# A change to a kernel

A Trainium2 kernel in raw Bass. Each change is traced through the code before it is run; then its result is given, and at the end why.

## The inputs

The reference program's inputs, by name, type and shape:

~~~text
x: float32 [8, 112, 512]
ctx_2048: float32 [8, 375, 512]
L0_attn_W_K: float32 [16, 128, 512]
L0_attn_W_Q: float32 [16, 128, 512]
L0_attn_W_V: float32 [16, 128, 512]
L0_attn_W_O: float32 [512, 2048]
L0_xattn_Wq: float32 [512, 512]
L0_xattn_Wk: float32 [512, 512]
L0_xattn_Wv: float32 [512, 512]
L0_ffn_gate_w: float32 [8, 512]
L0_ffn_expert_gate: float32 [8, 352, 512]
L0_ffn_expert_up: float32 [8, 352, 512]
L0_ffn_expert_down: float32 [8, 512, 352]
L0_ffn_shared_gate: float32 [704, 512]
L0_ffn_shared_up: float32 [704, 512]
L0_ffn_shared_down: float32 [512, 704]
~~~

## The kernel

This version passes the check below. Parts that the changes do not touch are left out, as marked.

~~~python
from contextlib import ExitStack
import concourse.bass as bass
from concourse import mybir
F32 = mybir.dt.float32
F32R = mybir.dt.float32r
U32 = mybir.dt.uint32
ALU = mybir.AluOpType
ACT = mybir.ActivationFunctionType
X = mybir.AxisListType.X
NB, T, D, NT = 8, 112, 512, 896
HT = NT // 2
KC = 4
NH, DH = 16, 128
M, MC, MS = 375, 3, 125
XH = 16
VW = 34
NE, NI, NCH = 8, 352, 28
class Queue:
    def __init__(self, name, sem):
        self.name, self.sem, self.n, self.ops, self.met = name, sem, 0, [], {}
    def needs(self, *tokens):
        for t in tokens:
# ... lines 23 to 28 left out
            if self.met.get(key, 0) < value:
                self.met[key] = value
                self.ops.append(("wait", sem, value))
    def __call__(self, fn, *tokens, inc=True):
        self.needs(*tokens)
        if inc:
            self.n += 1
            self.ops.append(("do", fn, self.sem))
            return (self.name, self.sem, self.n)
        self.ops.append(("do", fn, None))
        return None
    def load(self, fn, lane, *tokens):
        self.needs(*tokens)
        lane[2] += 16
        self.ops.append(("dma", fn, lane[1]))
        return (lane[0], lane[1], lane[2])
    def last(self):
        return (self.name, self.sem, self.n) if self.n else None
# ... lines 47 to 56 left out
def decoder_layer(nc, x_d, ctx_d, wqk_d, wv_d, wo_d, wqx_d, wkv_d, gw_d, moe_d, ident_d, mask_d, iota_d, out_d):
    stack = ExitStack()
    with stack:
        place = [nc.sbuf_base + 63 & ~63]
        top = nc.sbuf_usable_end & ~31
        def sb(name, shape, dt):
            n = 4
            for s in shape[1:]:
                n *= s
            t = nc.alloc_sbuf_tensor_at(name, shape, dt, offset=place[0])
            place[0] += n + 31 & ~31
            assert place[0] <= top, (name, place[0], top)
            return t
        banks = [stack.enter_context(nc.psum_tensor(f"bank{i}", [128, 512], F32)) for i in range(8)]
        def queue(name):
            return Queue(name, stack.enter_context(nc.semaphore("q_" + name)))
        pe, act, dve, pool, sp = (queue(n) for n in ("pe", "act", "dve", "pool", "sp"))
        def lane(name):
            return [name, stack.enter_context(nc.semaphore("d_" + name)), 0]
        def mm(out, w, m, start, stop, *needs, inc=False):
            return pe(lambda e: e.matmul(out, w, m, start=start, stop=stop), *needs, inc=inc)
        def mm3(out, w, m, first, last, *needs, inc=False):
            mm(out, w[0], m[0], first, False, *needs)
            mm(out, w[1], m[0], False, False)
            return mm(out, w[0], m[1], False, last, inc=inc)
        def tr(out, in_, idn, *needs, inc=False):
            return pe(lambda e: e.transpose(out, in_, idn), *needs, inc=inc)
        def copy_act(out, in_, *needs):
            return act(lambda e: e.activation(out, in_, ACT.Copy), *needs)
        def copy_dve(out, in_, *needs):
            return dve(lambda e: e.tensor_copy(out, in_), *needs)
        def tt(q, out, a, b, op, *needs):
            return q(lambda e: e.tensor_tensor(out, a, b, op), *needs)
        def split(out, src, *needs, lo=None):
            th = copy_act(out[0], src, *needs)
            return tt(lo or dve, out[1], src, out[0].bitcast(F32), ALU.subtract, th)
        def pair(name, shape):
            return sb(name + "_hi", shape, F32R), sb(name + "_lo", shape, F32R)
        def at(p, *idx):
            return p[0].__getitem__(idx), p[1].__getitem__(idx)
        ident = sb("ident", [128, 128], F32)
        xs = sb("xs", [T, NB, D], F32)
        xT = pair("xT", [128, KC, NT])
# ... lines 100 to 106 left out
        base = place[0]
        act(lambda e: e.preload_act_table_set("natural_log_exp_and_others"), inc=False)
        def rsqrt_start(y, v, t, *free):
            t = act(lambda e: e.activation(y, v, ACT.Ln), t, *free)
            return act(lambda e: e.activation(y, y, ACT.Exp, scale=-0.5), t)
        def rsqrt_end(y, v, tmp, t, *free):
            t = dve(lambda e: e.scalar_tensor_tensor(tmp, y, -0.5, y, ALU.mult, ALU.mult), t, *free)
            t = tt(dve, tmp, tmp, v, ALU.mult, t)
            return dve(lambda e: e.scalar_tensor_tensor(y, tmp, 1.5, y, ALU.add, ALU.mult), t)
# ... lines 116 to 119 left out
        n_xn = [0]
        def ln_stats(rows, j, R, *needs):
            t = dve(lambda e: e.bn_stats(st[0:R, j, :], rows), *needs)
            t = dve(lambda e: e.bn_aggr(mv[0:R, j, :], st[0:R, j, :]), t)
            t = dve(lambda e: e.tensor_scalar(ve[0:R, j:j + 1], mv[0:R, j, 1:2], 1e-5, None, ALU.add), t)
            return rsqrt_start(rstd[0:R, j:j + 1], ve[0:R, j:j + 1], t)
        def ln_apply(rows, j, R, t_rstd, bank, free, x_free, at0):
            i, r = n_xn[0] % xn_use[0], n_rt[0] % 2
            n_xn[0] += 1
            n_rt[0] += 1
            t = rt_free[r] = rsqrt_end(rstd[0:R, j:j + 1], ve[0:R, j:j + 1], rt[r][0:R, 0:1], t_rstd, rt_free[r])
            t = dve(lambda e: e.tensor_scalar(xn[i][0:R, :], rows, mv[0:R, j, 0:1], rstd[0:R, j:j + 1],
                                              ALU.subtract, ALU.mult), t, xn_free[i])
            for k in range(KC):
                tp = tr(bank[:, k * R:(k + 1) * R], xn[i][0:R, k * 128:(k + 1) * 128], ident[0:R, 0:R],
                        t, t_id, free, inc=k == KC - 1)
            xn_free[i] = tp
            return split(at(xT, slice(None), slice(None), slice(at0, at0 + R)),
                         bank[:, 0:KC * R].rearrange("p (k t) -> p k t", k=KC), tp, x_free)
        NA = 7
        xa = sb("xa", [128, NA, D], F32)
        mask = sb("mask", [T, T], F32)
        xn.append(sb("xn1", [128, D], F32))
        wqk_f = [sb(f"wqk_f{i}", [128, KC, 256], F32) for i in range(2)]
        wqk = [pair(f"wqk{i}", [128, KC, 256]) for i in range(2)]
        wv_f = sb("wv_f", [128, KC, 256], F32)
        wv = pair("wv", [128, KC, 256])
        wo_f = sb("wo_f", [128, 2, D], F32)
        wo = pair("wo", [128, 2, D])
        qk = [sb(f"qk{i}", [128, 2, NT], F32) for i in range(2)]
        vv = [sb(f"vv{i}", [T, NB, 256], F32) for i in range(2)]
        sm = [sb(f"sm{i}", [T, 4, T], F32) for i in range(2)]
        pp = [sb(f"pp{i}", [T, 4, T], F32) for i in range(2)]
# ... lines 153 to 157 left out
        end_a = place[0]
        ctx = [pair(f"ctx{i}", [128, KC, MS]) for i in range(2)]
        start_p = place[0]
        assert start_p <= top - 32768
        place[0] = top - 32768
        wkv = pair("wkv", [128, KC, 2, D])
        l_x = [lane(f"x{i}") for i in range(NA)]
        l_c, l_m = lane("ident"), lane("mask")
        l_wqk = [lane("wqk0"), lane("wqk1")]
        l_wv, l_wo, l_wx = lane("wv"), lane("wo"), lane("wx")
        wqk_stage = [None, None]
        wv_stage = wo_stage = None
        PJ, SB_, TB = banks[0:4], banks[4:6], banks[6:8]
        pj_free, s_free, tb_free = [None] * 4, [None] * 2, [None] * 2
        n_pj = [0]
        def pj_next():
            i = n_pj[0] % 4
            n_pj[0] += 1
            return i
        ISQ = 1.0 / float(DH) ** 0.5
        def prep_wqk(h, free):
            i = h % 2
            t = sp.load(lambda e: e.dma_start(wqk_f[i][:, :, :], wqk_d[h]), l_wqk[i], wqk_stage[i])
            t = split(at(wqk[i], slice(None)), wqk_f[i][:, :, :], t, free, lo=pool)
            wqk_stage[i] = t
            return t
        def prep_wv(p, free):
            nonlocal wv_stage
            t = sp.load(lambda e: e.dma_start(wv_f[:, :, :], wv_d[p]), l_wv, wv_stage)
            wv_stage = split(at(wv, slice(None)), wv_f[:, :, :], t, free, lo=pool)
            return wv_stage
        def prep_wo(p, free):
            nonlocal wo_stage
            t = sp.load(lambda e: e.dma_start(wo_f[:, :, :], wo_d[p]), l_wo, wo_stage)
            wo_stage = split(at(wo, slice(None)), wo_f[:, :, :], t, free, lo=pool)
            return wo_stage
        t_wqk = [None] * NH
        t_pj = [None] * NH
# ... lines 196 to 198 left out
        for j in range(4):
            t_x.append(sp.load(lambda e, j=j: e.dma_start(xa[:, j, :], x_d[j]), l_x[j]))
            if j == 0:
                t_id = sp.load(lambda e: e.dma_start(ident[:, :], ident_d), l_c)
        t_xT = [None] * NA
        t_rs = {}
        def norm_first(j):
            tb_free[j % 2] = t_xT[j] = ln_apply(xa[:, j, :], j, 128, t_rs[j], TB[j % 2], tb_free[j % 2], None, 128 * j)
        t_wqk[0] = prep_wqk(0, None)
        for j in range(4, NA):
            t_x.append(sp.load(lambda e, j=j: e.dma_start(xa[:, j, :], x_d[j]), l_x[j]))
        t_wvp = prep_wv(0, None)
        for j in range(NA):
            t_rs[j] = ln_stats(xa[:, j, :], j, 128, t_x[j])
            if j >= 1:
                norm_first(j - 1)
# ... lines 215 to 234 left out
        t_v = [None] * (NH // 2)
        def project_v(p):
            t_done = []
            for b in range(0, NB, 2):
                i = pj_next()
                for c in range(2):
                    for k in range(KC):
                        t = mm3(PJ[i][0:T, c * 256:c * 256 + 256],
                                at(xT, slice(None), k, slice((b + c) * T, (b + c + 1) * T)),
                                at(wv, slice(None), k, slice(None)), k == 0, k == KC - 1,
                                t_wvp, t_xT, pj_free[i], inc=k == KC - 1)
                f = copy_act if b % 4 else copy_dve
                pj_free[i] = f(vv[p % 2][:, b:b + 2, :], PJ[i][0:T, :].rearrange("p (c n) -> p c n", c=2), t,
                               t_av[2 * p - 3] if p >= 2 else None)
                t_done.append(pj_free[i])
            t_v[p] = t_done
            return t
# ... lines 252 to 271 left out
        def normalise(h):
            for g in range(2):
                t = dve(lambda e, g=g: e.reciprocal(rc[g][:, :], rs[g][:, :]), t_sm[g])
                t_pn[g] = tt(dve, pp[g][:, :, :], pp[g][:, :, :],
                             rc[g][:, :].unsqueeze(2).to_broadcast([T, 4, T]), ALU.mult, t)
# ... lines 277 to 287 left out
        def weighted_v(h):
            nonlocal t_z
            o = (h % 2) * 128
            t_done = [t_z]
            for g in range(2):
                i = pj_next()
                for c in range(4):
                    t = mm(PJ[i][:, c * T:(c + 1) * T], vv[h // 2 % 2][:, 4 * g + c, o:o + 128],
                           pt[g][:, c * T:(c + 1) * T], True, True, t_pt[g], t_v[h // 2], pj_free[i], inc=c == 3)
                pj_free[i] = split(at(zT, slice(None), h % 2, slice(g * HT, g * HT + HT)), PJ[i][:, 0:HT], t, t_wo_pe)
            t_av[h] = t
            t_z = pj_free[i]
# ... lines 300 to 309 left out
        t_wkv = []
        def prep_wkv(k, stage):
            t = sp.load(lambda e: e.dma_start(wv_f[:, :, :].rearrange("p a n -> p (a n)"),
                                              wkv_d[:, k * 1024:(k + 1) * 1024]), l_wx, stage)
            t_wkv.append(split(at(wkv, slice(None), k), wv_f[:, :, :].rearrange("p (a b) n -> p a (b n)", a=2),
                               t, lo=pool))
        l_cx = [lane("cx0"), lane("cx1")]
        t_ctx = {}
# ... lines 318 to 321 left out
        for h in range(NH):
# ... lines 323 to 330 left out
            transpose_p(h)
            if h + 1 < NH:
                scores(h + 1)
            weighted_v(h)
            if h + 1 < NH:
                normalise(h + 1)
            if h == NH - 1:
                prep_wkv(3, t_wkv[-1])
                for m in range(2):
                    f = wo_f[:, :, :].rearrange("p a n -> p (a n)")[:, m * 512:m * 512 + 500]
                    t = sp.load(lambda e, f=f, m=m: e.dma_start(f, ctx_d[0, m].rearrange("p a n -> p (a n)")),
                                l_cx[m], wo_stage)
                    t_ctx[0, m] = split(at(ctx[m], slice(None)), f.rearrange("p (a n) -> p a n", a=KC), t, lo=pool)
            if h % 2:
                if h + 1 < NH:
                    t_vpe = project_v(h // 2 + 1)
                project_o(h // 2)
                if h + 1 < NH:
                    t_wop = prep_wo(h // 2 + 1, t_wo_pe)
        l_r = [lane(f"r{b}") for b in range(NB)]
        t_rows = []
        for b in range(NB):
# ... lines 353 to 360 left out
        done_a = [q.last() for q in (pe, act, dve, pool)]
        xn_use[0] = 1
        NU = 2 * NB
        place[0] = start_p
        def sbl(name, shape, dt):
            n = 4
            for s in shape[1:]:
                n *= s
            n = n + 31 & ~31
            for region in regions:
                if region[0] + n <= region[1]:
                    t = nc.alloc_sbuf_tensor_at(name, shape, dt, offset=region[0])
                    region[0] += n
                    return t
            raise AssertionError((name, regions))
        regions = [[base, base + NA * D * 4]]
        ep = []
        for i in range(4):
            ep.append((sbl(f"ep{i}_hi", [MS, 4 * T], F32R), sbl(f"ep{i}_lo", [MS, 4 * T], F32R)))
        regions = [[base + NA * D * 4, end_a], [start_p, top - 32768]]
        def pairl(name, shape):
            return sbl(name + "_hi", shape, F32R), sbl(name + "_lo", shape, F32R)
        kT = [sbl(f"kT{i}", [128, 8, M], F32R) for i in range(2)]
        qT = [sbl(f"qT{i}", [128, 8, 2, T], F32R) for i in range(2)]
        wqx = pairl("wqx", [128, KC, D])
        vb = [sbl(f"vb{i}", [MS, MC, XH, VW], F32R) for i in range(2)]
        kk = [sbl(f"kk{i}", [MS, XH, 4, 16], F32R) for i in range(2)]
        ctx += [pairl(f"ctx{i}", [128, KC, MS]) for i in (2, 3)]
        ctx_f = [sbl(f"ctx_f{i}", [128, KC, MS], F32) for i in range(2)]
        wx_f = sbl("wx_f", [128, 256], F32)
        ee = [sbl(f"ee{i}", [MS, 4 * T], F32) for i in range(2)]
        ep += [pairl(f"ep{i}", [MS, 4 * T]) for i in (4, 5)]
        oo = [sbl(f"oo{i}", [VW, 4 * T], F32) for i in range(2)]
        sq = [sbl(f"sq{i}", [MS, 256], F32) for i in range(2)]
        kn = [sbl(f"kn{i}", [MS, 256], F32) for i in range(2)]
        ss = [sbl(f"ss{i}", [MS, XH], F32) for i in range(2)]
        rr = [sbl(f"rr{i}", [MS, XH], F32) for i in range(2)]
        rq = [sbl(f"rq{i}", [MS, XH], F32) for i in range(2)]
        zz = sbl("zz", [T, 4, 16], F32)
        zc = sbl("zc", [T, 4], F32)
        gw_f = sbl("gw_f", [128, KC, NE], F32)
        gw = pairl("gw", [128, KC, NE])
# ... lines 403 to 405 left out
        ix8 = sbl("ix8", [T, 8], U32)
        ixf = sbl("ixf", [T, 8], F32)
        w2 = sbl("w2", [T, 2], F32)
        cm0 = sbl("cm0", [T, NE], F32)
        cm1 = sbl("cm1", [T, NE], F32)
        comb = sbl("comb", [T, NB, NE], F32)
        iot = sbl("iot", [T, NE], F32)
        t_wqx = []
        t = None
        for k in range(2 * KC):
            t = sp.load(lambda e, k=k: e.dma_start(wx_f[:, :], wqx_d[:, k * 256:(k + 1) * 256]), l_wx, done_a, t)
            t = split(at(wqx, slice(None), k // 2, slice(k % 2 * 256, k % 2 * 256 + 256)), wx_f[:, :], t, done_a, lo=pool)
        t_wqx = t
        t_one = None
        for i in range(2):
            pool(lambda e, i=i: e.memset(vb[i][:, :, :, 32:33].bitcast(F32), 1.0), done_a)
            t_one = pool(lambda e, i=i: e.memset(vb[i][:, :, :, 33:34].bitcast(F32), 0.0), done_a)
        t_zero = [dve(lambda e, i=i: e.memset(qT[i][:, :, :, :].bitcast(F32), 0.0), done_a) for i in range(2)]
        KB, SX, AB, TX = banks[0:2], banks[2:5], banks[5], banks[6:8]
        kb_free, sx_free, tx_free = pj_free[0:2], [pj_free[2], pj_free[3], s_free[0]], list(tb_free)
        ab_free = s_free[1]
        n_kb, n_sx, n_tx, n_ep = [0], [0], [0], [0]
        def turn(c, n):
            i = c[0] % n
            c[0] += 1
            return i
        ctx_stage = [done_a, done_a]
        ctx_use = [None, None, done_a, done_a]
        def load_ctx(b, m):
            n = b * MC + m
            if b >= NB:
                return
            i, j = n % 2, n % 4
            t = sp.load(lambda e: e.dma_start(ctx_f[i][:, :, :], ctx_d[b, m]), l_cx[i], ctx_stage[i])
            ctx_stage[i] = t_ctx[b, m] = split(at(ctx[j], slice(None)), ctx_f[i][:, :, :], t, ctx_use[j], lo=pool)
        vb_free, kT_free, qT_free = [done_a] * 2, [done_a] * 2, [done_a] * 2
        sq_free, kn_free, kk_free = [done_a] * 2, [done_a] * 2, [done_a] * 2
        t_kT, t_qT, t_vb = [None] * NU, [None] * NU, [None] * NU
        rows = {}
        n_row = [0]
        def rms(i, src, R, t):
            t_sq = t = act(lambda e: e.activation(sq[i][0:R, :], src, ACT.Square), t, sq_free[i])
            t = dve(lambda e: e.tensor_reduce(ss[i][0:R, :], sq[i][0:R, :].rearrange("p (h d) -> p h d", d=16),
                                              X, ALU.add), t, kn_free[i])
            sq_free[i] = t
            return t_sq, dve(lambda e: e.tensor_scalar(ss[i][0:R, :], ss[i][0:R, :], 1.0 / 16, 1e-6, ALU.mult, ALU.add), t)
        def kv_rows(u, m):
            if u >= NU:
                return
            b, hf = u // 2, u % 2
            j = (b * MC + m) % 4
            i = turn(n_kb, 2)
            for k in range(KC):
                t = mm3(KB[i][0:MS, :], at(ctx[j], slice(None), k, slice(None)),
                        at(wkv, slice(None), k, hf, slice(None)), k == 0, k == KC - 1,
                        t_ctx[b, m], t_wkv, kb_free[i], inc=k == KC - 1)
            ctx_use[j] = t
            r = turn(n_row, 2)
            src = KB[i][0:MS, 0:256]
            t_sq, t_r = rms(r, src, MS, t)
            v = KB[i][0:MS, 256:512].rearrange("p (h d) -> p h d", d=16)
            vh, vl = vb[u % 2][:, m, :, 0:16], vb[u % 2][:, m, :, 16:32]
            t = copy_act(vh, v, t, vb_free[u % 2], t_one)
            t_r = rsqrt_start(rr[r][0:MS, :], ss[r][0:MS, :], t_r)
            t_vb[u] = tt(dve, vl, v, vh.bitcast(F32), ALU.subtract, t, vb_free[u % 2])
            rows[u, m] = (i, r, src, MS, [t_sq, t_r, t_vb[u]])
            if hf and m < 2:
                load_ctx(b + 1, m + 1)
            if hf and m == 2:
                load_ctx(b + 2, 0)
        def q_rows(u):
            if u >= NU:
                return
            b, hf = u // 2, u % 2
            i = turn(n_kb, 2)
            for k in range(KC):
                t = mm3(KB[i][0:T, 0:256], at(xT, slice(None), k, slice(b * T, (b + 1) * T)),
                        at(wqx, slice(None), k, slice(hf * 256, hf * 256 + 256)), k == 0, k == KC - 1,
                        t_xT2[b], t_wqx, kb_free[i], inc=k == KC - 1)
            t_q_pe[b] = t
            r = turn(n_row, 2)
            t_sq, t_r = rms(r, KB[i][0:T, 0:256], T, t)
            t_r = rsqrt_start(rr[r][0:T, :], ss[r][0:T, :], t_r)
            rows[u, "q"] = (i, r, KB[i][0:T, 0:256], T, [t_sq, t_r])
        def finish_rows(u, m):
            if u >= NU:
                return
            i, r, src, R, t = rows.pop((u, m))
            t = rsqrt_end(rr[r][0:R, :], ss[r][0:R, :], rq[r][0:R, :], t)
            t = tt(dve, kn[r][0:R, :].rearrange("p (h d) -> p h d", d=16), src.rearrange("p (h d) -> p h d", d=16),
                   rr[r][0:R, :].unsqueeze(2).to_broadcast([R, XH, 16]), ALU.mult, t, kn_free[r])
            kb_free[i] = t
            row = kn[r][0:R, :].rearrange("p (h d) -> p h d", d=16)
            twice = row.unsqueeze(2).to_broadcast([R, XH, 2, 16])
            o = kk[r][0:R, :, :, :]
            if m == "q":
                hi, lo, first = o[:, :, 0:2, :], o[:, :, 2:4, :], o[:, :, 0, :]
            else:
                o = o.rearrange("p h (a c) d -> p h a c d", c=2)
                hi, lo, first = o[:, :, :, 0, :], o[:, :, :, 1, :], kk[r][0:R, :, 0, :]
            t = copy_dve(hi, twice, t, kk_free[r])
            first2 = first.bitcast(F32).unsqueeze(2).to_broadcast([R, XH, 2, 16])
            t = tt(dve, lo, twice, first2, ALU.subtract, t)
            kn_free[r] = t
            rows[u, m] = (r, R, t)
        def turn_rows(u, m):
            if u >= NU:
                return
            r, R, t = rows.pop((u, m))
            s = kk[r][0:R, :, :, :].bitcast(F32).rearrange("p (g h) a d -> p g (h a d)", h=2)
            for c in range(2):
                i = turn(n_tx, 2)
                for g in range(4):
                    tp = tr(TX[i][:, g * R:(g + 1) * R], s[:, 4 * c + g, :], ident[0:R, 0:R], t, tx_free[i], inc=g == 3)
                src = TX[i][:, 0:4 * R].rearrange("p (g t) -> p g t", g=4)
                if m == "q":
                    for o in range(2):
                        tx_free[i] = copy_act(qT[u % 2][64 * o:64 * o + 64, 4 * c:4 * c + 4, o, :],
                                              src[64 * o:64 * o + 64], tp, qT_free[u % 2], t_zero)
                    t_qT[u] = tx_free[i]
                else:
                    tx_free[i] = copy_act(kT[u % 2][:, 4 * c:4 * c + 4, m * MS:(m + 1) * MS], src, tp, kT_free[u % 2])
                    t_kT[u] = tx_free[i]
            kk_free[r] = tp
        ee_free, ep_free = [done_a] * 2, [done_a + t_rows] * 6
        oo_free = [done_a] * 2
        probs = {}
        outs = {}
        n_ee = [0]
        n_oo = [0]
        def score_quad(u, q):
            if u >= NU:
                return
            for m in range(MC):
                i = turn(n_sx, 3)
                for c in range(2):
                    t = mm(SX[i][0:MS, c * 2 * T:(c + 1) * 2 * T], kT[u % 2][:, 2 * q + c, m * MS:(m + 1) * MS],
                           qT[u % 2][:, 2 * q + c, :, :], True, True, t_kT[u], t_qT[u], sx_free[i], inc=c == 1)
                if m == MC - 1 and q == 3:
                    kT_free[u % 2] = qT_free[u % 2] = t
                e, p = turn(n_ee, 2), turn(n_ep, 6)
                t = act(lambda en, e=e, i=i: en.activation(ee[e][:, :], SX[i][0:MS, 0:4 * T], ACT.Exp, scale=0.25),
                        t, ee_free[e])
                sx_free[i] = t
                t = copy_dve(ep[p][0][:, :], ee[e][:, :], t, ep_free[p])
                t = tt(pool if m in LO_POOL else dve, ep[p][1][:, :], ee[e][:, :], ep[p][0][:, :].bitcast(F32),
                       ALU.subtract, t, ep_free[p])
                ee_free[e] = t
                probs[u, q, m] = (p, t)
        LO_POOL = (1,)
        def value_quad(u, q):
            nonlocal ab_free
            for c in range(4):
                for m in range(MC):
                    p, t = probs[u, q, m]
                    w = vb[u % 2][:, m, 4 * q + c, :]
                    o = AB[0:VW, c * T:(c + 1) * T]
                    mm(o, w, ep[p][0][:, c * T:(c + 1) * T], m == 0, False, t, t_vb[u], t_one, ab_free)
                    t = mm(o, w, ep[p][1][:, c * T:(c + 1) * T], False, m == MC - 1, inc=c == 3)
                    if c == 3:
                        ep_free[p] = t
            if q == 3:
                vb_free[u % 2] = t
            i = turn(n_oo, 2)
            ab_free = copy_act(oo[i][:, :], AB[0:VW, 0:4 * T], t, oo_free[i])
            outs[u, q] = (i, ab_free)
        t_zz = done_a
        t_row2 = list(t_rows)
        def out_quad(u, q):
            nonlocal t_zz
            b, hf = u // 2, u % 2
            i, t = outs.pop((u, q))
            j = turn(n_tx, 2)
            for c in range(4):
                tp = tr(TX[j][0:T, c * VW:(c + 1) * VW], oo[i][:, c * T:(c + 1) * T], ident[0:VW, 0:VW], t,
                        tx_free[j], inc=c == 3)
            oo_free[i] = tp
            o = TX[j][0:T, 0:4 * VW].rearrange("p (c w) -> p c w", w=VW)
            t0 = dve(lambda e: e.reciprocal(zc[:, :], o[:, :, 32]), tp, t_zz)
            t1 = dve(lambda e: e.tensor_reduce(zz[:, :, :], o[:, :, 0:32].rearrange("p c (a d) -> p c d a", a=2),
                                               X, ALU.add), tp, t_zz)
            tx_free[j] = t1
            t = tt(dve, zz[:, :, :], zz[:, :, :], zc[:, :].unsqueeze(2).to_broadcast([T, 4, 16]), ALU.mult, t0, t1)
            n = (hf * XH + 4 * q) * 16
            t_zz = t_row2[b] = tt(dve, xs[:, b, n:n + 64].rearrange("p (c d) -> p c d", d=16),
                                  xs[:, b, n:n + 64].rearrange("p (c d) -> p c d", d=16), zz[:, :, :], ALU.add,
                                  t, t_row2[b], t_ln[b])
        t_ln = [None] * NB
        t_xT2, t_xT3, t_comb = [None] * NB, [None] * NB, [None] * NB
        t_q_pe = [None] * NB
        t_rt = done_a
        t_n2, t_n3 = {}, {}
        def second_norm(b, part):
            if b >= NB:
                return
            if part == 0:
                t_n2[b] = ln_stats(xs[:, b, :], b, T, t_rows[b], t_xa)
            else:
                j = turn(n_tx, 2)
                tx_free[j] = t_xT2[b] = ln_apply(xs[:, b, :], b, T, t_n2[b], TX[j], tx_free[j], done_a, b * T)
                t_ln[b] = t_xT2[b]
        def third_norm(b, part):
            if b < 0:
                return
            if part == 0:
                t_n3[b] = ln_stats(xs[:, b, :], b, T, t_row2[b])
            else:
                j = turn(n_tx, 2)
                tx_free[j] = t_xT3[b] = ln_apply(xs[:, b, :], b, T, t_n3[b], TX[j], tx_free[j], t_q_pe[b], b * T)
        t_xa = t_xT[NA - 1]
        load_ctx(0, 2)
        load_ctx(1, 0)
        kv_rows(0, 0)
        second_norm(0, 0)
        finish_rows(0, 0)
        kv_rows(0, 1)
        second_norm(0, 1)
        turn_rows(0, 0)
        finish_rows(0, 1)
        kv_rows(0, 2)
        turn_rows(0, 1)
        finish_rows(0, 2)
        q_rows(0)
        turn_rows(0, 2)
        finish_rows(0, "q")
        kv_rows(1, 0)
        turn_rows(0, "q")
        finish_rows(1, 0)
        score_quad(0, 0)
        t = sp.load(lambda e: e.dma_start(gw_f[:, :, :], gw_d), l_wx, t_wqx)
        t_iot = sp.load(lambda e: e.dma_start(iot[:, :], iota_d), l_wx)
        t_gw = split(at(gw, slice(None)), gw_f[:, :, :], t_iot, done_a, lo=pool)
        for u in range(NU):
            n = u + 1
            b, hf = u // 2, u % 2
            score_quad(u, 1)
            q_rows(n)
            turn_rows(n, 0)
            value_quad(u, 0)
            finish_rows(n, "q")
            score_quad(u, 2)
            kv_rows(n, 1)
            value_quad(u, 1)
            out_quad(u, 0)
            if hf == 0:
                third_norm(b - 1, 0)
            finish_rows(n, 1)
            turn_rows(n, "q")
            score_quad(u, 3)
            kv_rows(n, 2)
            value_quad(u, 2)
            out_quad(u, 1)
            if hf == 0:
                second_norm(b + 1, 0)
            finish_rows(n, 2)
            turn_rows(n, 1)
            value_quad(u, 3)
            out_quad(u, 2)
            if hf == 0:
                third_norm(b - 1, 1)
                second_norm(b + 1, 1)
            turn_rows(n, 2)
            kv_rows(n + 1, 0)
            out_quad(u, 3)
            score_quad(n, 0)
            finish_rows(n + 1, 0)
        third_norm(NB - 1, 0)
        third_norm(NB - 1, 1)
        def route(b):
            nonlocal t_rt
            i = turn(n_kb, 2)
            for k in range(KC):
                t = mm3(KB[i][0:T, 0:NE], at(xT, slice(None), k, slice(b * T, (b + 1) * T)),
                        at(gw, slice(None), k, slice(None)), k == 0, k == KC - 1, t_xT3[b], t_gw, kb_free[i],
                        inc=k == KC - 1)
            l = KB[i][0:T, 0:NE]
            t = dve(lambda e: e.tensor_reduce(r1[:, 0:1], l, X, ALU.max, negate=True), t, t_rt)
            t = act(lambda e: e.activation(pr[:, :], l, ACT.Exp, bias=r1[:, 0:1], accum_out=r1[:, 1:2]), t)
            kb_free[i] = t
            t = dve(lambda e: e.reciprocal(r1[:, 2:3], r1[:, 1:2]), t)
            t = dve(lambda e: e.tensor_scalar(pr[:, :], pr[:, :], r1[:, 2:3], None, ALU.mult), t)
            t = dve(lambda e: e.max(mx8[:, :], pr[:, :]), t)
            t0 = dve(lambda e: e.max_index(ix8[:, :], mx8[:, :], pr[:, :]), t)
            t0 = copy_dve(ixf[:, :], ix8[:, :], t0)
            t = tt(dve, r1[:, 3:4], mx8[:, 0:1], mx8[:, 1:2], ALU.add, t)
            t = dve(lambda e: e.tensor_scalar(r1[:, 3:4], r1[:, 3:4], 1e-20, None, ALU.add), t)
            t = dve(lambda e: e.reciprocal(r1[:, 3:4], r1[:, 3:4]), t)
            t = dve(lambda e: e.tensor_scalar(w2[:, :], mx8[:, 0:2], r1[:, 3:4], None, ALU.mult), t)
            ta = dve(lambda e: e.tensor_scalar(cm0[:, :], iot[:, :], ixf[:, 0:1], w2[:, 0:1], ALU.is_equal, ALU.mult),
                     t, t0, t_iot)
            tb = dve(lambda e: e.tensor_scalar(cm1[:, :], iot[:, :], ixf[:, 1:2], w2[:, 1:2], ALU.is_equal, ALU.mult),
                     t, t0)
            t_rt = t_comb[b] = tt(dve, comb[:, b, :], cm0[:, :], cm1[:, :], ALU.add, ta, tb)
# ... lines 699 to 701 left out
        place[0] = base
# ... lines 703 to 710 left out
        AC, GU = banks[0:4], banks[4:8]
# ... lines 712 to 792 left out
def kernel(x, ctx_2048, L0_attn_W_K, L0_attn_W_Q, L0_attn_W_V, L0_attn_W_O, L0_xattn_Wq, L0_xattn_Wk, L0_xattn_Wv,
# ... lines 794 to 798 left out
    def c(a):
        return np.ascontiguousarray(a)
    def inner(a):
        a = np.asarray(a)
        a = np.swapaxes(a, -1, -2)
        a = a.reshape(a.shape[:-2] + (KC, 128, a.shape[-1]))
        return np.swapaxes(a, -2, -3)
    wk, wq, wv = (np.asarray(a) for a in (L0_attn_W_K, L0_attn_W_Q, L0_attn_W_V))
    wqk = inner(np.concatenate([wq, wk], axis=1))
    wvp = inner(wv.reshape(NH // 2, 2 * DH, D))
    wo = np.asarray(L0_attn_W_O).T.reshape(NH // 2, 2, DH, D).transpose(0, 2, 1, 3)
    ctx = inner(np.asarray(ctx_2048).reshape(NB, MC, MS, D))
    wcat = np.concatenate([np.asarray(L0_xattn_Wk), np.asarray(L0_xattn_Wv)], axis=0)
    wcat = wcat.reshape(2, XH, 16, 2, D).transpose(0, 3, 1, 2, 4).reshape(2 * 512, D)
    wkv = inner(wcat).reshape(128, KC * 1024)
    wqx = inner(L0_xattn_Wq).reshape(128, KC * D)
    gw = inner(L0_ffn_gate_w)
# ... lines 816 to 826 left out
    arrays = {
# ... lines 828 to 830 left out
        "iota": np.tile(np.arange(NE, dtype=np.float32), (T, 1)),
    }
    nc = bacc.Bacc("TRN2", target_bir_lowering=False, num_devices=1)
    args = [nc.dram_tensor(k, a.shape, mybir.dt.from_np(a.dtype), kind="ExternalInput").ap() for k, a in arrays.items()]
    out = nc.dram_tensor("out", (NB, T, D), F32, kind="ExternalOutput").ap()
# ... lines 836 to 839 left out
~~~

## The check

Each version is built for the chip and then run in the instruction-level simulator with its race detector on. The run must end, and the outputs must be finite and agree with the reference within bounds. A version can fail by a data race, a semaphore race, a deadlock, NaN or inf, wrong values, a read of memory that it has not written, or a refusal by the build. The simulator fills memory that was never written with NaN and refuses most reads of bytes that still belong to an earlier tile.

## Change 1, to the kernel above

~~~diff
--- before.py
+++ after.py
@@ -134,14 +134,21 @@
                 tp = tr(bank[:, k * R:(k + 1) * R], xn[i][0:R, k * 128:(k + 1) * 128], ident[0:R, 0:R],
                         t, t_id, free, inc=k == KC - 1)
             xn_free[i] = tp
-            return split(at(xT, slice(None), slice(None), slice(at0, at0 + R)),
-                         bank[:, 0:KC * R].rearrange("p (k t) -> p k t", k=KC), tp, x_free)
+            to = at(xT, slice(None), slice(None), slice(at0, at0 + R))
+            src = bank[:, 0:KC * R].rearrange("p (k t) -> p k t", k=KC)
+            return to, src, copy_act(to[0], src, tp, x_free)
+        def ln_rest(to, src, t):
+            return tt(dve, to[1], src, to[0].bitcast(F32), ALU.subtract, t)
         NA = 7
         xa = sb("xa", [128, NA, D], F32)
         mask = sb("mask", [T, T], F32)
         xn.append(sb("xn1", [128, D], F32))
+        place_f = place[0]
         wqk_f = [sb(f"wqk_f{i}", [128, KC, 256], F32) for i in range(2)]
+        wqx_f = nc.alloc_sbuf_tensor_at("wqx_f", [128, KC, D], F32, offset=place_f)
+        place_w = place[0]
         wqk = [pair(f"wqk{i}", [128, KC, 256]) for i in range(2)]
+        wqx = [nc.alloc_sbuf_tensor_at(f"wqx{i}", [128, KC, D], F32R, offset=place_w + i * KC * D * 4) for i in range(2)]
         wv_f = sb("wv_f", [128, KC, 256], F32)
         wv = pair("wv", [128, KC, 256])
         wo_f = sb("wo_f", [128, 2, D], F32)
@@ -164,7 +171,7 @@
         l_x = [lane(f"x{i}") for i in range(NA)]
         l_c, l_m = lane("ident"), lane("mask")
         l_wqk = [lane("wqk0"), lane("wqk1")]
-        l_wv, l_wo, l_wx = lane("wv"), lane("wo"), lane("wx")
+        l_wv, l_wo, l_wx, l_wq, l_g = (lane(n) for n in ("wv", "wo", "wx", "wq", "g"))
         wqk_stage = [None, None]
         wv_stage = wo_stage = None
         PJ, SB_, TB = banks[0:4], banks[4:6], banks[6:8]
@@ -203,7 +210,8 @@
         t_xT = [None] * NA
         t_rs = {}
         def norm_first(j):
-            tb_free[j % 2] = t_xT[j] = ln_apply(xa[:, j, :], j, 128, t_rs[j], TB[j % 2], tb_free[j % 2], None, 128 * j)
+            tb_free[j % 2] = t_xT[j] = ln_rest(*ln_apply(xa[:, j, :], j, 128, t_rs[j], TB[j % 2], tb_free[j % 2],
+                                                        None, 128 * j))
         t_wqk[0] = prep_wqk(0, None)
         for j in range(4, NA):
             t_x.append(sp.load(lambda e, j=j: e.dma_start(xa[:, j, :], x_d[j]), l_x[j]))
@@ -334,6 +342,8 @@
             weighted_v(h)
             if h + 1 < NH:
                 normalise(h + 1)
+            if h == NH - 2:
+                t_wqx = sp.load(lambda e: e.dma_start(wqx_f[:, :, :].rearrange("p a n -> p (a n)"), wqx_d), l_wq, wqk_stage)
             if h == NH - 1:
                 prep_wkv(3, t_wkv[-1])
                 for m in range(2):
@@ -341,6 +351,7 @@
                     t = sp.load(lambda e, f=f, m=m: e.dma_start(f, ctx_d[0, m].rearrange("p a n -> p (a n)")),
                                 l_cx[m], wo_stage)
                     t_ctx[0, m] = split(at(ctx[m], slice(None)), f.rearrange("p (a n) -> p a n", a=KC), t, lo=pool)
+                t_wqx = split([w[:, :, :] for w in wqx], wqx_f[:, :, :], t_wqx, t_pj[NH - 1], lo=pool)
             if h % 2:
                 if h + 1 < NH:
                     t_vpe = project_v(h // 2 + 1)
@@ -377,21 +388,18 @@
         ep = []
         for i in range(4):
             ep.append((sbl(f"ep{i}_hi", [MS, 4 * T], F32R), sbl(f"ep{i}_lo", [MS, 4 * T], F32R)))
-        regions = [[base + NA * D * 4, end_a], [start_p, top - 32768]]
+        regions = [[base + NA * D * 4, place_f], [place_w + 2 * KC * D * 4, end_a], [place_f, place_w], [start_p, top - 32768]]
         def pairl(name, shape):
             return sbl(name + "_hi", shape, F32R), sbl(name + "_lo", shape, F32R)
         kT = [sbl(f"kT{i}", [128, 8, M], F32R) for i in range(2)]
         qT = [sbl(f"qT{i}", [128, 8, 2, T], F32R) for i in range(2)]
-        wqx = pairl("wqx", [128, KC, D])
         vb = [sbl(f"vb{i}", [MS, MC, XH, VW], F32R) for i in range(2)]
         kk = [sbl(f"kk{i}", [MS, XH, 4, 16], F32R) for i in range(2)]
         ctx += [pairl(f"ctx{i}", [128, KC, MS]) for i in (2, 3)]
         ctx_f = [sbl(f"ctx_f{i}", [128, KC, MS], F32) for i in range(2)]
-        wx_f = sbl("wx_f", [128, 256], F32)
-        ee = [sbl(f"ee{i}", [MS, 4 * T], F32) for i in range(2)]
+        ee = [sbl(f"ee{i}", [MS, 4 * T], F32) for i in range(3)]
         ep += [pairl(f"ep{i}", [MS, 4 * T]) for i in (4, 5)]
         oo = [sbl(f"oo{i}", [VW, 4 * T], F32) for i in range(2)]
-        sq = [sbl(f"sq{i}", [MS, 256], F32) for i in range(2)]
         kn = [sbl(f"kn{i}", [MS, 256], F32) for i in range(2)]
         ss = [sbl(f"ss{i}", [MS, XH], F32) for i in range(2)]
         rr = [sbl(f"rr{i}", [MS, XH], F32) for i in range(2)]
@@ -410,12 +418,6 @@
         cm1 = sbl("cm1", [T, NE], F32)
         comb = sbl("comb", [T, NB, NE], F32)
         iot = sbl("iot", [T, NE], F32)
-        t_wqx = []
-        t = None
-        for k in range(2 * KC):
-            t = sp.load(lambda e, k=k: e.dma_start(wx_f[:, :], wqx_d[:, k * 256:(k + 1) * 256]), l_wx, done_a, t)
-            t = split(at(wqx, slice(None), k // 2, slice(k % 2 * 256, k % 2 * 256 + 256)), wx_f[:, :], t, done_a, lo=pool)
-        t_wqx = t
         t_one = None
         for i in range(2):
             pool(lambda e, i=i: e.memset(vb[i][:, :, :, 32:33].bitcast(F32), 1.0), done_a)
@@ -439,86 +441,78 @@
             t = sp.load(lambda e: e.dma_start(ctx_f[i][:, :, :], ctx_d[b, m]), l_cx[i], ctx_stage[i])
             ctx_stage[i] = t_ctx[b, m] = split(at(ctx[j], slice(None)), ctx_f[i][:, :, :], t, ctx_use[j], lo=pool)
         vb_free, kT_free, qT_free = [done_a] * 2, [done_a] * 2, [done_a] * 2
-        sq_free, kn_free, kk_free = [done_a] * 2, [done_a] * 2, [done_a] * 2
+        kn_free, kk_free = [done_a] * 2, [done_a] * 2
         t_kT, t_qT, t_vb = [None] * NU, [None] * NU, [None] * NU
         rows = {}
         n_row = [0]
-        def rms(i, src, R, t):
-            t_sq = t = act(lambda e: e.activation(sq[i][0:R, :], src, ACT.Square), t, sq_free[i])
-            t = dve(lambda e: e.tensor_reduce(ss[i][0:R, :], sq[i][0:R, :].rearrange("p (h d) -> p h d", d=16),
-                                              X, ALU.add), t, kn_free[i])
-            sq_free[i] = t
-            return t_sq, dve(lambda e: e.tensor_scalar(ss[i][0:R, :], ss[i][0:R, :], 1.0 / 16, 1e-6, ALU.mult, ALU.add), t)
-        def kv_rows(u, m):
-            if u >= NU:
-                return
+        kx = "q"
+        def rows_pe(u, m):
             b, hf = u // 2, u % 2
-            j = (b * MC + m) % 4
-            i = turn(n_kb, 2)
-            for k in range(KC):
-                t = mm3(KB[i][0:MS, :], at(ctx[j], slice(None), k, slice(None)),
-                        at(wkv, slice(None), k, hf, slice(None)), k == 0, k == KC - 1,
-                        t_ctx[b, m], t_wkv, kb_free[i], inc=k == KC - 1)
-            ctx_use[j] = t
-            r = turn(n_row, 2)
-            src = KB[i][0:MS, 0:256]
-            t_sq, t_r = rms(r, src, MS, t)
-            v = KB[i][0:MS, 256:512].rearrange("p (h d) -> p h d", d=16)
-            vh, vl = vb[u % 2][:, m, :, 0:16], vb[u % 2][:, m, :, 16:32]
-            t = copy_act(vh, v, t, vb_free[u % 2], t_one)
-            t_r = rsqrt_start(rr[r][0:MS, :], ss[r][0:MS, :], t_r)
-            t_vb[u] = tt(dve, vl, v, vh.bitcast(F32), ALU.subtract, t, vb_free[u % 2])
-            rows[u, m] = (i, r, src, MS, [t_sq, t_r, t_vb[u]])
-            if hf and m < 2:
-                load_ctx(b + 1, m + 1)
-            if hf and m == 2:
-                load_ctx(b + 2, 0)
-        def q_rows(u):
-            if u >= NU:
-                return
-            b, hf = u // 2, u % 2
-            i = turn(n_kb, 2)
-            for k in range(KC):
-                t = mm3(KB[i][0:T, 0:256], at(xT, slice(None), k, slice(b * T, (b + 1) * T)),
-                        at(wqx, slice(None), k, slice(hf * 256, hf * 256 + 256)), k == 0, k == KC - 1,
-                        t_xT2[b], t_wqx, kb_free[i], inc=k == KC - 1)
-            t_q_pe[b] = t
-            r = turn(n_row, 2)
-            t_sq, t_r = rms(r, KB[i][0:T, 0:256], T, t)
-            t_r = rsqrt_start(rr[r][0:T, :], ss[r][0:T, :], t_r)
-            rows[u, "q"] = (i, r, KB[i][0:T, 0:256], T, [t_sq, t_r])
-        def finish_rows(u, m):
-            if u >= NU:
-                return
-            i, r, src, R, t = rows.pop((u, m))
+            i, r = turn(n_kb, 2), turn(n_row, 2)
+            if m == kx:
+                for k in range(KC):
+                    t = mm3(KB[i][0:T, 0:256], at(xT, slice(None), k, slice(b * T, (b + 1) * T)),
+                            at(wqx, slice(None), k, slice(hf * 256, hf * 256 + 256)), k == 0, k == KC - 1,
+                            t_xT2[b], t_wqx, kb_free[i], inc=k == KC - 1)
+                t_q_pe[b] = t
+                rows[u, m] = [i, r, T, t]
+            else:
+                j = (b * MC + m) % 4
+                for k in range(KC):
+                    t = mm3(KB[i][0:MS, :], at(ctx[j], slice(None), k, slice(None)),
+                            at(wkv, slice(None), k, hf, slice(None)), k == 0, k == KC - 1,
+                            t_ctx[b, m], t_wkv, kb_free[i], inc=k == KC - 1)
+                ctx_use[j] = t
+                rows[u, m] = [i, r, MS, t]
+        def rows_square(u, m):
+            i, r, R, t = rows[u, m]
+            src = KB[i][0:R, 0:256]
+            t_s = act(lambda e: e.activation(kn[r][0:R, :], src, ACT.Square), t, kn_free[r])
+            t_v = t_s
+            if m != kx:
+                t_v = copy_act(vb[u % 2][:, m, :, 0:16], KB[i][0:MS, 256:512].rearrange("p (h d) -> p h d", d=16), t,
+                               vb_free[u % 2], t_one)
+            rows[u, m] += [t_s, t_v]
+        def rows_sum(u, m):
+            i, r, R, t, t_s, t_v = rows[u, m]
+            t = dve(lambda e: e.tensor_reduce(ss[r][0:R, :], kn[r][0:R, :].rearrange("p (h d) -> p h d", d=16),
+                                              X, ALU.add), t_s, kn_free[r])
+            rows[u, m][3] = dve(lambda e: e.tensor_scalar(ss[r][0:R, :], ss[r][0:R, :], 1.0 / 16, 1e-6, ALU.mult,
+                                                          ALU.add), t)
+            if m != kx:
+                vh, vl = vb[u % 2][:, m, :, 0:16], vb[u % 2][:, m, :, 16:32]
+                t_vb[u] = tt(dve, vl, KB[i][0:MS, 256:512].rearrange("p (h d) -> p h d", d=16), vh.bitcast(F32),
+                             ALU.subtract, t_v, vb_free[u % 2])
+        def rows_root(u, m):
+            i, r, R, t = rows[u, m][0:4]
+            rows[u, m][3] = rsqrt_start(rr[r][0:R, :], ss[r][0:R, :], t)
+        def rows_finish(u, m):
+            i, r, R, t, t_s, t_v = rows[u, m]
             t = rsqrt_end(rr[r][0:R, :], ss[r][0:R, :], rq[r][0:R, :], t)
-            t = tt(dve, kn[r][0:R, :].rearrange("p (h d) -> p h d", d=16), src.rearrange("p (h d) -> p h d", d=16),
-                   rr[r][0:R, :].unsqueeze(2).to_broadcast([R, XH, 16]), ALU.mult, t, kn_free[r])
+            t = tt(dve, kn[r][0:R, :].rearrange("p (h d) -> p h d", d=16),
+                   KB[i][0:R, 0:256].rearrange("p (h d) -> p h d", d=16),
+                   rr[r][0:R, :].unsqueeze(2).to_broadcast([R, XH, 16]), ALU.mult, t, t_s, t_v, kn_free[r])
             kb_free[i] = t
             row = kn[r][0:R, :].rearrange("p (h d) -> p h d", d=16)
             twice = row.unsqueeze(2).to_broadcast([R, XH, 2, 16])
             o = kk[r][0:R, :, :, :]
-            if m == "q":
+            if m == kx:
                 hi, lo, first = o[:, :, 0:2, :], o[:, :, 2:4, :], o[:, :, 0, :]
             else:
                 o = o.rearrange("p h (a c) d -> p h a c d", c=2)
                 hi, lo, first = o[:, :, :, 0, :], o[:, :, :, 1, :], kk[r][0:R, :, 0, :]
             t = copy_dve(hi, twice, t, kk_free[r])
             first2 = first.bitcast(F32).unsqueeze(2).to_broadcast([R, XH, 2, 16])
-            t = tt(dve, lo, twice, first2, ALU.subtract, t)
-            kn_free[r] = t
-            rows[u, m] = (r, R, t)
-        def turn_rows(u, m):
-            if u >= NU:
-                return
-            r, R, t = rows.pop((u, m))
+            kn_free[r] = rows[u, m][3] = tt(dve, lo, twice, first2, ALU.subtract, t)
+        def rows_turn(u, m):
+            i, r, R, t = rows.pop((u, m))[0:4]
             s = kk[r][0:R, :, :, :].bitcast(F32).rearrange("p (g h) a d -> p g (h a d)", h=2)
             for c in range(2):
                 i = turn(n_tx, 2)
                 for g in range(4):
                     tp = tr(TX[i][:, g * R:(g + 1) * R], s[:, 4 * c + g, :], ident[0:R, 0:R], t, tx_free[i], inc=g == 3)
                 src = TX[i][:, 0:4 * R].rearrange("p (g t) -> p g t", g=4)
-                if m == "q":
+                if m == kx:
                     for o in range(2):
                         tx_free[i] = copy_act(qT[u % 2][64 * o:64 * o + 64, 4 * c:4 * c + 4, o, :],
                                               src[64 * o:64 * o + 64], tp, qT_free[u % 2], t_zero)
@@ -527,15 +521,14 @@
                     tx_free[i] = copy_act(kT[u % 2][:, 4 * c:4 * c + 4, m * MS:(m + 1) * MS], src, tp, kT_free[u % 2])
                     t_kT[u] = tx_free[i]
             kk_free[r] = tp
-        ee_free, ep_free = [done_a] * 2, [done_a + t_rows] * 6
+        ee_free, ep_free = [done_a] * 3, [done_a + t_rows] * 6
         oo_free = [done_a] * 2
         probs = {}
         outs = {}
         n_ee = [0]
         n_oo = [0]
-        def score_quad(u, q):
-            if u >= NU:
-                return
+        LO_POOL = (0, 1)
+        def score_pe(u, q):
             for m in range(MC):
                 i = turn(n_sx, 3)
                 for c in range(2):
@@ -543,17 +536,21 @@
                            qT[u % 2][:, 2 * q + c, :, :], True, True, t_kT[u], t_qT[u], sx_free[i], inc=c == 1)
                 if m == MC - 1 and q == 3:
                     kT_free[u % 2] = qT_free[u % 2] = t
-                e, p = turn(n_ee, 2), turn(n_ep, 6)
+                e = turn(n_ee, 3)
                 t = act(lambda en, e=e, i=i: en.activation(ee[e][:, :], SX[i][0:MS, 0:4 * T], ACT.Exp, scale=0.25),
                         t, ee_free[e])
                 sx_free[i] = t
+                probs[u, q, m] = (e, t)
+        def score_split(u, q):
+            for m in range(MC):
+                e, t = probs[u, q, m]
+                p = turn(n_ep, 6)
                 t = copy_dve(ep[p][0][:, :], ee[e][:, :], t, ep_free[p])
                 t = tt(pool if m in LO_POOL else dve, ep[p][1][:, :], ee[e][:, :], ep[p][0][:, :].bitcast(F32),
                        ALU.subtract, t, ep_free[p])
                 ee_free[e] = t
                 probs[u, q, m] = (p, t)
-        LO_POOL = (1,)
-        def value_quad(u, q):
+        def value_pe(u, q):
             nonlocal ab_free
             for c in range(4):
                 for m in range(MC):
@@ -571,15 +568,18 @@
             outs[u, q] = (i, ab_free)
         t_zz = done_a
         t_row2 = list(t_rows)
-        def out_quad(u, q):
-            nonlocal t_zz
-            b, hf = u // 2, u % 2
+        def out_pe(u, q):
             i, t = outs.pop((u, q))
             j = turn(n_tx, 2)
             for c in range(4):
                 tp = tr(TX[j][0:T, c * VW:(c + 1) * VW], oo[i][:, c * T:(c + 1) * T], ident[0:VW, 0:VW], t,
                         tx_free[j], inc=c == 3)
             oo_free[i] = tp
+            outs[u, q] = (j, tp)
+        def out_add(u, q):
+            nonlocal t_zz
+            b, hf = u // 2, u % 2
+            j, tp = outs.pop((u, q))
             o = TX[j][0:T, 0:4 * VW].rearrange("p (c w) -> p c w", w=VW)
             t0 = dve(lambda e: e.reciprocal(zc[:, :], o[:, :, 32]), tp, t_zz)
             t1 = dve(lambda e: e.tensor_reduce(zz[:, :, :], o[:, :, 0:32].rearrange("p c (a d) -> p c d a", a=2),
@@ -596,81 +596,83 @@
         t_rt = done_a
         t_n2, t_n3 = {}, {}
         def second_norm(b, part):
-            if b >= NB:
-                return
             if part == 0:
                 t_n2[b] = ln_stats(xs[:, b, :], b, T, t_rows[b], t_xa)
+            elif part == 1:
+                j = turn(n_tx, 2)
+                t_n2[b] = (j,) + ln_apply(xs[:, b, :], b, T, t_n2[b], TX[j], tx_free[j], done_a, b * T)
             else:
-                j = turn(n_tx, 2)
-                tx_free[j] = t_xT2[b] = ln_apply(xs[:, b, :], b, T, t_n2[b], TX[j], tx_free[j], done_a, b * T)
-                t_ln[b] = t_xT2[b]
+                j, *rest = t_n2[b]
+                tx_free[j] = t_xT2[b] = t_ln[b] = ln_rest(*rest)
         def third_norm(b, part):
-            if b < 0:
-                return
             if part == 0:
                 t_n3[b] = ln_stats(xs[:, b, :], b, T, t_row2[b])
+            elif part == 1:
+                j = turn(n_tx, 2)
+                t_n3[b] = (j,) + ln_apply(xs[:, b, :], b, T, t_n3[b], TX[j], tx_free[j], t_q_pe[b], b * T)
             else:
-                j = turn(n_tx, 2)
-                tx_free[j] = t_xT3[b] = ln_apply(xs[:, b, :], b, T, t_n3[b], TX[j], tx_free[j], t_q_pe[b], b * T)
+                j, *rest = t_n3[b]
+                tx_free[j] = t_xT3[b] = ln_rest(*rest)
+        def step(new, mid, old, quad, nxt, prev, norm):
+            if old:
+                rows_turn(*old)
+            if mid:
+                rows_sum(*mid)
+                rows_root(*mid)
+            if quad:
+                value_pe(*quad)
+            if prev:
+                out_add(*prev)
+            if nxt:
+                score_pe(*nxt)
+            if mid:
+                rows_finish(*mid)
+            if nxt:
+                score_split(*nxt)
+            if norm:
+                norm[0](*norm[1:])
+            if new:
+                rows_pe(*new)
+                rows_square(*new)
+                u, m = new
+                if u % 2 and m in (0, 1):
+                    load_ctx(u // 2 + 1, m + 1)
+                if u % 2 and m == 2:
+                    load_ctx(u // 2 + 2, 0)
+            if quad:
+                out_pe(*quad)
+            if norm:
+                if norm[2] == 1:
+                    norm[0](norm[1], 2)
         t_xa = t_xT[NA - 1]
         load_ctx(0, 2)
         load_ctx(1, 0)
-        kv_rows(0, 0)
+        t_iot = sp.load(lambda e: e.dma_start(gw_f[:, :, :], gw_d), l_g, done_a)
+        t_iot = sp.load(lambda e: e.dma_start(iot[:, :], iota_d), l_g, done_a)
+        t_gw = split(at(gw, slice(None)), gw_f[:, :, :], t_iot, done_a, lo=pool)
+        items = [(0, 0), (0, 1), (0, 2), (0, kx)]
+        items += [(u, m) for u in range(1, NU) for m in (kx, 0, 1, 2)] + [None] * 8
+        quads = [(u, q) for u in range(NU) for q in range(4)] + [None]
+        norms = {}
+        for b in range(1, NB):
+            norms[2 * b - 2, 0] = (second_norm, b, 0)
+            norms[2 * b - 2, 1] = (second_norm, b, 1)
+            norms[2 * b, 2] = (third_norm, b - 1, 0)
+            norms[2 * b, 3] = (third_norm, b - 1, 1)
         second_norm(0, 0)
-        finish_rows(0, 0)
-        kv_rows(0, 1)
         second_norm(0, 1)
-        turn_rows(0, 0)
-        finish_rows(0, 1)
-        kv_rows(0, 2)
-        turn_rows(0, 1)
-        finish_rows(0, 2)
-        q_rows(0)
-        turn_rows(0, 2)
-        finish_rows(0, "q")
-        kv_rows(1, 0)
-        turn_rows(0, "q")
-        finish_rows(1, 0)
-        score_quad(0, 0)
-        t = sp.load(lambda e: e.dma_start(gw_f[:, :, :], gw_d), l_wx, t_wqx)
-        t_iot = sp.load(lambda e: e.dma_start(iot[:, :], iota_d), l_wx)
-        t_gw = split(at(gw, slice(None)), gw_f[:, :, :], t_iot, done_a, lo=pool)
-        for u in range(NU):
-            n = u + 1
-            b, hf = u // 2, u % 2
-            score_quad(u, 1)
-            q_rows(n)
-            turn_rows(n, 0)
-            value_quad(u, 0)
-            finish_rows(n, "q")
-            score_quad(u, 2)
-            kv_rows(n, 1)
-            value_quad(u, 1)
-            out_quad(u, 0)
-            if hf == 0:
-                third_norm(b - 1, 0)
-            finish_rows(n, 1)
-            turn_rows(n, "q")
-            score_quad(u, 3)
-            kv_rows(n, 2)
-            value_quad(u, 2)
-            out_quad(u, 1)
-            if hf == 0:
-                second_norm(b + 1, 0)
-            finish_rows(n, 2)
-            turn_rows(n, 1)
-            value_quad(u, 3)
-            out_quad(u, 2)
-            if hf == 0:
-                third_norm(b - 1, 1)
-                second_norm(b + 1, 1)
-            turn_rows(n, 2)
-            kv_rows(n + 1, 0)
-            out_quad(u, 3)
-            score_quad(n, 0)
-            finish_rows(n + 1, 0)
+        second_norm(0, 2)
+        LEAD = 6
+        for s in range(LEAD):
+            step(items[s], items[s - 1] if s else None, items[s - 2] if s > 1 else None,
+                 None, quads[0] if s == LEAD - 1 else None, None, None)
+        for s in range(4 * NU):
+            step(items[s + LEAD], items[s + LEAD - 1], items[s + LEAD - 2],
+                 quads[s], quads[s + 1], quads[s - 1] if s else None, norms.get((s // 4, s % 4)))
+        out_add(NU - 1, 3)
         third_norm(NB - 1, 0)
         third_norm(NB - 1, 1)
+        third_norm(NB - 1, 2)
         def route(b):
             nonlocal t_rt
             i = turn(n_kb, 2)
~~~

### Trace

1. Hunks in order.
   - `ln_apply` now returns `(to, src, token)` after the ACT copy, and `ln_rest` does the DVE subtract.
   - `wqx_f` is placed over `wqk_f`, and `wqx0/1` over the `wqk` pairs.
   - Lanes `l_wq` and `l_g` are new.
   - The `wqx` load moves to h = 14 and its split to h = 15.
   - `regions` becomes four pieces.
   - `sq`, `wx_f` and the later `wqx` go, and `ee` becomes three.
   - The row helpers become `rows_pe/square/sum/root/finish/turn`, with the square landing in `kn`.
   - Scores, outputs and norms are each cut in two or three.
   - `LO_POOL` becomes (0, 1).
   - `step` with `LEAD = 6` replaces the unit loop.

2. Are the aliases for `wqx` ordered? `wqk_f` is 2 × 4096 = 8192 bytes, equal to `[KC, D]` fp32. The load waits `wqk_stage`, both pool subtracts. `scores(15)` is already issued in trip 14, so head 15's projection and its weights should precede it; `project_qk` itself is left out. The split waits `t_pj[NH - 1]`, on an in-order PE queue, before overwriting the `wqk` pairs. The left-out body limits this check, but nothing printed contradicts it.

3. Does the space still fit?
   - Region 1 is mask 448 + `xn1` 2048 = 2496. Region 3 is 8192.
   - Region 2 from printed sizes is 62464, plus what the uses show for `pt`, `zT`, `rs` and `rc` (3584 + 14336 + 128), so about 80512.
   - First fit: kT 24000, qT 14336, vb 13056 and kk 8192 reach 59584 in region 2. `ctx2_hi` (2016) goes to region 1.
   - Three ctx parts, ctx_f, ee and three ep parts reach 80416. The fourth ep part, oo and kn take 7424 of region 3.
   - The small tiles are about 1600. Region 1 has 480 left, region 2 has at least 96, region 3 has 768, and the rest is 256 for `comb` in region 4.
   - The old layout needed about 109120 against 107584 in its first region, so region 4 held at least about 1536. `comb` fits.

4. Is reusing `kn` for the square safe? ACT writes `kn[r]` after `kn_free[r]`. Item s−2 set that in `rows_finish` at step s−1, before item s is squared. The reduce waits `t_s`, and the later multiply follows the reduce through the `rsqrt_start` and `rsqrt_end` tokens. `ss`, `rr` and `rq` ride on the same chain. Closed.

5. Is `kb_free` still enough without `t_vb`? The multiply waits `t, t_s, t_v`. Its DVE count lies above that of the `vl` subtract, and every increment is 1, so reaching it includes the subtract. The `vl` read of the bank waits `t_v`, so ACT and DVE do not overlap there.

6. The `ee` and `ep` rings: `score_pe(nxt)` uses three `ee` slots, freed by the preceding `score_split`. `value_pe(quad)` sets `ep_free` for its three slots. The next split takes the other three, whose tokens the preceding `value_pe` set. Closed.

7. The `TX` banks: `TX = banks[6:8]`, so two banks, shared by `rows_turn` (two turns), `out_pe` (one) and a norm (one). `out_pe` does `j = turn(n_tx, 2)`, transposes into `TX[j]`, sets `outs[u, q] = (j, tp)`, and leaves `tx_free[j]` unchanged. Only `out_add` sets `tx_free[j] = t1`, and that is called as `prev` one step later. What uses `TX` in between?

8. Within one step first, for the norm. Part 1 takes a bank, `out_pe` takes the other, and then part 2 runs `ln_rest` and sets the first bank's `tx_free`. No third turn falls between, so this place holds.

9. Across the step boundary, by hand.
   - The prelude's `rows_turn` calls take two turns each, at s = 2 to 5: items 0 to 3. `second_norm(0, 1)` took one before them, turn 0. So `n_tx` is 9 when the main loop begins.
   - Main s = 0: `old = items[4]`, turns 9 and 10 (banks 1, 0). The norm is `(second_norm, 1, 0)`, with no turn. `out_pe(0, 0)` takes turn 11, bank 1, writing `TX[1][0:T, 0:136]`.
   - Main s = 1: the first act is `if old: rows_turn(*old)` with `items[5]` = (1, 0). `c = 0` takes turn 12, bank 0; `c = 1` takes turn 13, bank 1. Its transposes write `TX[1][:, 0:4 * R]` and wait `t` and `tx_free[1]`. That token is the ACT copy of the previous `rows_turn`, from before `out_pe`.
   - Only afterwards comes `if prev: out_add(*prev)`, whose DVE reads of `TX[1]` wait `tp` of `out_pe` and `t_zz`.

10. Could anything else order these two? `rows_turn` waits on DVE tokens from `rows_finish` in step 0, which precede `out_add` in DVE order. So no PE wait covers the later DVE read. In the other direction, DVE in step 1 runs `rows_sum` and the rsqrt work, waiting on ACT squares from step 0, and then `out_add` waits on the older `tp`. Nothing makes it wait for the new transposes or for the ACT copy out of the bank.
    The PE write and the DVE read of bank 7 are therefore unordered, on the same partitions and columns. The ACT copy reads that bank beside the DVE read as well. The Trainium skill's PSUM page says two engines on one bank × quadrant at once is a collision, even for two reads.

11. Does it recur? `rows_turn` always covers both banks, so the parity of `j` cannot save it. `old` is non-empty up to s = 59, and every step from 1 on repeats the pattern. `out_add` then also replaces the ACT token in `tx_free[j]`.

12. The rest, briefly. `third_norm(b - 1, 0)` at s = 8b + 2 follows the last `out_add` of batch b − 1 at s = 8b. `second_norm(b)` ends at 8b − 7, before `rows_pe` of its q item at 8b − 6. `load_ctx` waits the `ctx_use` just set. Lane `l_g` is awaited at the full 32. Every token is issued before its wait, so no cycle appears.

13. Weighing: the missing release of `TX[j]` between `out_pe` and `out_add` holds on every schedule as an absent ordering. Wrong values from overwritten outputs would follow from it, but the race detector should object at the access itself. The forecast is a data race in PSUM, on a `TX` bank, between `rows_turn` and `out_add`.

Verdict before the run: it fails with a data race (chance of passing: 4 in 100).

### Result

The version failed with a data race.

~~~text
PsumBankConflict: PSUM bank conflict (core 0): DVE READ(bank7) and the earlier PE WRITE(bank7) both use PSUM bank 7, partitions 0-31, and nothing orders them: the earlier instruction is PE instruction #2460 and engine DVE is only synchronized with PE instructions through #2452.
Prior Instruction I-10006 :  PE Matmult out=[dt.float32@bank7_set+375:[[512, 128], [1, 125]]] in=[dt.float32@ident_49_set:[[128, 125], [1, 125]], dt.float32@kk1_118_set+896:[[1024, 125], [1, 128]]] start_tensor_calc=True stop_tensor_calc=True is_transpose=True tile_size=(128, 128) tile_position=(0, 0)  update:S[q_pe]++1
Current Instruction I-4393 : DVE Reciprocal wait:S[q_pe]>=315 out=[dt.float32@zc_143_set:[[4, 112], [1, 4]]] in=[dt.float32@bank7_set+32:[[512, 112], [34, 4]]]  update:S[q_dve]++1
~~~

## Trying a fix

Step 9 found it. PE #2460 is the eighth transpose of `rows_turn(1, 0)`: `kk1` offset 896 gives c = 1, g = 3, and 375 is 3 × 125. DVE's count #2452 ends `out_pe(0, 0)`; its bank7 `Reciprocal` belongs to `out_add(0, 0)`.

~~~diff
--- before.py
+++ after.py
@@ -615,4 +615,6 @@
                 tx_free[j] = t_xT3[b] = ln_rest(*rest)
         def step(new, mid, old, quad, nxt, prev, norm):
+            if prev:
+                out_add(*prev)
             if old:
                 rows_turn(*old)
@@ -622,6 +624,4 @@
             if quad:
                 value_pe(*quad)
-            if prev:
-                out_add(*prev)
             if nxt:
                 score_pe(*nxt)
~~~

`out_add` now sets `tx_free[j]` to its reduce before `rows_turn` takes either bank, and the reduce follows the reciprocal on DVE. Its own waits name tokens issued earlier, so no cycle forms; space and counts stay. `third_norm` part 0 still follows the last add. The recounted `kb_free`, `ee`, `ep`, `kT` and `vb` rings close. The remaining risk is a fault in left-out code, or one hidden behind step 1. Chance of passing: 88 in 100.

The patched version passed the check.

The pass confirms that reading the bank out before `rows_turn` takes it removes the conflict; the patched version was not run on a chip. The patch cures the fault and keeps the split, since `out_add` still runs one step after `out_pe`. On DVE `out_add` now comes before `rows_sum`, and the new transposes of that bank wait for its reads. No other printed place needs mending.

## Why change 1 failed

A PSUM bank × quadrant may be taken again by another engine only once that engine is ordered after its last reader, here by that reader's token or another wait that covers it; that rule comes from the code. Before the change, `out_quad` set `tx_free[j]` to `t1` before any other turn. A run on the chip could go wrong too: the PSUM page of the Trainium skill gives TensorE writing and VectorE reading one bank × quadrant at once as a collision with wrong data, and here the transposes may also overwrite unread outputs.

The trace in hindsight. Steps 7, 9, 10 and 11 decided it, step 9 above all, and their finding of a missing order holds. One clause of step 10 is wrong: before `out_add`, DVE runs only `rows_sum` in that step, since `rows_root` calls `rsqrt_start`, which is ACT work, and `rsqrt_end` comes later in `rows_finish`. The missing order is the same without it. The result settles that the build has space, as step 3 summed, although that sum took the left-out `pt`, `zT`, `rs` and `rc` sizes from their uses. Step 2 rested on the unseen `project_qk`; the pass of the patched version supports it in the simulator. The ACT copy beside the DVE read, in step 10, is not named by the message and was not run apart; moving `out_add` first orders that pair as well.

To carry over. When a function that fills and drains a rotating PSUM bank is cut in two, check every turn of that rotation between the halves: the slot's free token must be set by the last reader before the next taker looks it up, unless another wait already orders that taker after the reader.
